# A change to a kernel

A Trainium2 kernel in raw Bass for eight cores. Each change is traced through the code before it is run; then its result is given, and at the end why.

## The inputs

From the reference program:

~~~python
kernel_name = 'mk_prb_d1_jaxref_1024_f3efc2'
def setup_inputs(seed: int = 0):
    np.random.seed(seed)
    _w = jnp.asarray
    def _L0_attn_setup():
        import jax, jax.numpy as jnp
        import numpy as np
        NUM_HEADS = 16
        DIM = 1024
        HARMONICS = 32
        B, L = (2, 2048)
        def holo_linear(x, basis, phase, amp):
            resonance = jnp.einsum('bli,hi->blh', x, basis)
            w = amp * jnp.cos(phase)
            return jnp.einsum('blh,oh->blo', resonance, w)
        key = jax.random.key(seed)
        ks = jax.random.split(key, 13)
        two_pi = 2.0 * np.pi
        def make_proj(k0, k1):
            basis = jax.random.normal(k0, (HARMONICS, DIM), dtype=jnp.float32)
            basis = basis / jnp.linalg.norm(basis, axis=1, keepdims=True)
            phase = jax.random.normal(k1, (DIM, HARMONICS), dtype=jnp.float32) * two_pi
            amp = jnp.ones((DIM, HARMONICS), dtype=jnp.float32) / HARMONICS
            return (basis, phase, amp)
        x = jax.random.normal(ks[0], (B, L, DIM), dtype=jnp.float32)
        bq, pq, aq = make_proj(ks[1], ks[2])
        bk, pk, ak = make_proj(ks[3], ks[4])
        bv, pv, av = make_proj(ks[5], ks[6])
        bo, po, ao = make_proj(ks[7], ks[8])
        return {'x': x, 'basis_q': bq, 'phase_q': pq, 'amp_q': aq, 'basis_k': bk, 'phase_k': pk, 'amp_k': ak, 'basis_v': bv, 'phase_v': pv, 'amp_v': av, 'basis_o': bo, 'phase_o': po, 'amp_o': ao}
    _L0_attn_in = _L0_attn_setup()
    def _L0_ffn_setup():
        import jax, jax.numpy as jnp
        import numpy as np
        B, S, D = (1, 2048, 1024)
        E, K, F = (8, 2, 1408)
        NS = 2
        SCALE = 2.5
        def _swiglu_mlp(x, wg, wu, wd):
            return jax.nn.silu(x @ wg) * (x @ wu) @ wd
        key = jax.random.key(seed)
        ks = jax.random.split(key, 8)
        s = 0.02
        return {'hidden_states': jax.random.normal(ks[0], (B, S, D), jnp.float32), 'gate_w': jax.random.normal(ks[1], (E, D), jnp.float32) * s, 'w_gate': jax.random.normal(ks[2], (E, D, F), jnp.float32) * s, 'w_up': jax.random.normal(ks[3], (E, D, F), jnp.float32) * s, 'w_down': jax.random.normal(ks[4], (E, F, D), jnp.float32) * s, 'sw_gate': jax.random.normal(ks[5], (D, F * NS), jnp.float32) * s, 'sw_up': jax.random.normal(ks[6], (D, F * NS), jnp.float32) * s, 'sw_down': jax.random.normal(ks[7], (F * NS, D), jnp.float32) * s}
    _L0_ffn_in = _L0_ffn_setup()
    _d = {
        "L0_attn_x": _L0_attn_in["x"],
        "L0_attn_basis_q": _L0_attn_in["basis_q"],
        "L0_attn_phase_q": _L0_attn_in["phase_q"],
        "L0_attn_amp_q": _L0_attn_in["amp_q"],
        "L0_attn_basis_k": _L0_attn_in["basis_k"],
        "L0_attn_phase_k": _L0_attn_in["phase_k"],
        "L0_attn_amp_k": _L0_attn_in["amp_k"],
        "L0_attn_basis_v": _L0_attn_in["basis_v"],
        "L0_attn_phase_v": _L0_attn_in["phase_v"],
        "L0_attn_amp_v": _L0_attn_in["amp_v"],
        "L0_attn_basis_o": _L0_attn_in["basis_o"],
        "L0_attn_phase_o": _L0_attn_in["phase_o"],
        "L0_attn_amp_o": _L0_attn_in["amp_o"],
        "L0_ffn_gate_w": _L0_ffn_in["gate_w"],
        "L0_ffn_w_gate": _L0_ffn_in["w_gate"],
        "L0_ffn_w_up": _L0_ffn_in["w_up"],
        "L0_ffn_w_down": _L0_ffn_in["w_down"],
        "L0_ffn_sw_gate": _L0_ffn_in["sw_gate"],
        "L0_ffn_sw_up": _L0_ffn_in["sw_up"],
        "L0_ffn_sw_down": _L0_ffn_in["sw_down"],
    }
    _x0 = _d["L0_attn_x"]
    _d["L0_attn_x"] = jax.random.normal(jax.random.fold_in(jax.random.key(seed), 1), (8, 2048, 1024), dtype=_x0.dtype)
    del _x0
    return _d
~~~

## The kernel

This version passes the check below. Parts that the changes do not touch are left out, as marked.

~~~python
import numpy as np
from contextlib import ExitStack
import concourse.bass as bass
import concourse.mybir as mybir
from concourse.bass_utils import run_bass_kernel_spmd
F32 = mybir.dt.float32
BF16 = mybir.dt.bfloat16
I32 = mybir.dt.int32
AF = mybir.ActivationFunctionType
ALU = mybir.AluOpType
AX = mybir.AxisListType.X
T = 2048
D = 1024
NC8 = 8
NT = 16
NTG = 4
NHEAD = 16
HARM = 32
E = 8
NFM = 11
NMOE = E * NFM
NFS = 22
NHID = NMOE + NFS
GSZ = 4
BIG = 100.0
EPS_LN = 1e-5
TWO_PI = 6.283185307179586
HALF_PI = 1.5707963267948966
INV_2PI = 1.0 / TWO_PI
PI_LO = 3.1415925
FBLK = ((0, 512), (512, 512), (1024, 384))
MT = NT
WPIECES = ((0, 1), (2, 3), (4,), (5,))
NG = NHEAD // 4
STEPS = [(qb, g, kc, pr) for qb in range(NTG) for g in range(NG)
         for kc in range(NT) for pr in range(2)]
NSTEP = len(STEPS)
NUNIT = NFS * NTG
FILL0, FILL1 = 30, 500
WDA = 8
def blocks_done(s):
    return max(0, min(4 * NUNIT, (s + 1 - FILL0) * 4 * NUNIT // (FILL1 - FILL0)))
def units_at(s, part):
    return [q // 4 for q in range(blocks_done(s - 1), blocks_done(s)) if q % 4 == part]
C_BQ, C_BK, C_BV, C_BO, C_GW, C_PH, C_AM, NPAR = 0, 256, 512, 768, 1024, 1088, 2112, 3136
SEM_NAMES = (
# ... lines 47 to 52 left out
    "t_st", "a_exp", "t_pv", "v_pv", "v_rn", "t_ro", "a_ro",
    "dws0", "dws1", "dwd", "t_xg", "a_th", "v_h", "t_xu", "v_gl",
    "dxa", "dxb", "t_dn", "v_o", "doa", "dob",
    "t_g", "t_u", "t_gt", "t_x0", "t_x1", "t_y", "a_si", "a_x0", "a_x1", "a_y",
    "v_g", "v_gt", "v_y", "d_g0", "g_scd", "dwe0", "dwe1",
) + tuple(f"d_g1_{e}" for e in range(8)) + tuple(f"d_sc_{e}" for e in range(8))
def build_nc():
    nc = bass.Bass("TRN2", target_bir_lowering=False)
    x_h = nc.dram_tensor("x", [T, D], F32, kind="ExternalInput")
    par_h = nc.dram_tensor("par", [128, NPAR], F32, kind="ExternalInput")
    w_gate_h = nc.dram_tensor("w_gate", [E, D, 1408], F32, kind="ExternalInput")
    w_up_h = nc.dram_tensor("w_up", [E, D, 1408], F32, kind="ExternalInput")
    w_down_h = nc.dram_tensor("w_down", [E, 1408, D], F32, kind="ExternalInput")
    sw_gate_h = nc.dram_tensor("sw_gate", [D, 2816], F32, kind="ExternalInput")
    sw_up_h = nc.dram_tensor("sw_up", [D, 2816], F32, kind="ExternalInput")
    sw_down_h = nc.dram_tensor("sw_down", [2816, D], F32, kind="ExternalInput")
    out_h = nc.dram_tensor("out", [T, D], F32, kind="ExternalOutput")
    xn_d = nc.dram_tensor("xn_d", [T, D], BF16, kind="Internal")
    list_d = nc.dram_tensor("list_d", [128 * 128, 2], F32, kind="Internal")
    def sb(name, shape, dtype, stack, side=None):
        if side is None:
            return stack.enter_context(nc.sbuf_tensor(name, shape, dtype))
        return stack.enter_context(nc.sbuf_tensor(name, shape, dtype, side=side))
    def pt(name, shape, dtype, stack):
        return stack.enter_context(nc.psum_tensor(name, shape, dtype))
# ... lines 78 to 87 left out
    list_sb = sb("list_sb", [128, 256], F32, so)
    tok_idx = sb("tok_idx", [128, 128], I32, so)
    ntile = sb("ntile", [128, 8], I32, so)
    w_bd = sb("w_bd", [128, D], BF16, so)
    reso4 = sb("reso4", [128, T], BF16, so)
    st1 = ExitStack()
    sb("scratch_gap", [128, 2 * T], BF16, st1)
    w_bf = sb("w_bf", [128, 4 * 256], BF16, st1)
    w_am = sb("w_am", [32, 512], BF16, st1)
    basq = sb("basq", [128, NC8 * HARM], BF16, st1)
# ... lines 98 to 150 left out
    g_all = sb("g_all", [128, NFS * T], BF16, st_g)
# ... lines 152 to 170 left out
    hg = [sb(f"hg{b}", [128, 512], F32, st_a) for b in range(2)]
# ... lines 172 to 174 left out
    p_f = [pt(f"p_f{b}", [128, 512], F32, st2p) for b in range(2)]
# ... lines 176 to 184 left out
    st4.close()
    st_g.close()
    st5 = ExitStack()
    xg0 = sb("xg0", [128, D], BF16, st5)
    xg1 = [sb(f"xg1_{b}", [128, D], BF16, st5) for b in range(2)]
    xgT0 = [sb(f"xgT0_{b}", [128, D], BF16, st5) for b in range(2)]
    xgT1 = [sb(f"xgT1_{b}", [128, D], BF16, st5) for b in range(2)]
    silu = [sb(f"silu{b}", [128, 512], BF16, st5) for b in range(2)]
    g_tm = [sb(f"g_tm{b}", [128, 1408], BF16, st5) for b in range(2)]
    gT = [sb(f"gT{b}", [128, 1408], BF16, st5) for b in range(2)]
    y_sb = [sb(f"y_sb{b}", [128, D], F32, st5) for b in range(2)]
    weg, weu, wed = [], [], []
    for b in range(2):
        side = "right" if b == 0 else None
        weg.append(sb(f"weg{b}", [128, NC8 * 1408], BF16, st5, side=side))
        weu.append(sb(f"weu{b}", [128, NC8 * 1408], BF16, st5, side=side))
        wed.append(sb(f"wed{b}", [128, NFM * D], BF16, st5))
    st5p = ExitStack()
    p_g = [pt(f"p_g{b}", [128, 512], F32, st5p) for b in range(2)]
    p_u = [pt(f"p_u{b}", [128, 512], F32, st5p) for b in range(2)]
    p_y = [pt(f"p_y{b}", [128, 512], F32, st5p) for b in range(2)]
    p_gt = pt("p_gt", [128, 1024], BF16, st5p)
    p_xt = pt("p_xt", [128, 1024], BF16, st5p)
    st5p.close()
    st5.close()
    so.close()
    def v3(th):
        return th.ap().rearrange("p (i e) -> p i e", e=8)
    def b3(th16):
        return bass.AP(th16, 0, [[16, 128], [1, 16], [0, 8]])
    def fm(th, c, tg):
        return th[:, c * T + tg * 512: c * T + tg * 512 + 512]
    def expert_tiles(eng, count, tile, rest):
        def go(t):
            tile(t)
            if t + 1 < MT:
                with eng.If_cmp(count, t + 1, "IS_GT"):
                    go(t + 1)
                with eng.Else():
                    rest(t + 1)
            else:
                rest(MT)
        go(0)
    def tile_counts(eng):
        regs = [eng.alloc_register(f"nt{e}_{eng.engine.name}") for e in range(E)]
        for e in range(E):
            eng.reg_load(regs[e], ntile[0:1, e:e + 1])
        return regs
    def slot_col(th, e, t, w=1):
        return th[:, (e * MT + t) * w:(e * MT + t + 1) * w]
    def weight_piece(e, j):
        b = e % 2
        if j < 4:
            dst, src = (weg[b], w_gate_h) if j < 2 else (weu[b], w_up_h)
            c0 = (j % 2) * 4
            return (dst.ap()[:, c0 * 1408:(c0 + 4) * 1408].rearrange("p (c f) -> p c f", c=4),
                    src[e, c0 * 128:(c0 + 4) * 128, :].rearrange("(c p) f -> p c f", p=128))
        f0, f1 = (0, 6) if j == 4 else (6, NFM)
        return (wed[b].ap()[:, f0 * D:f1 * D].rearrange("p (c f) -> p c f", c=f1 - f0),
                w_down_h[e, f0 * 128:f1 * 128, :].rearrange("(c p) f -> p c f", p=128))
    def wd_chunk(f):
        return (wd_a, f * D) if f < WDA else (wd_b, (f - WDA) * D)
    def tensor_program(te, S):
# ... lines 248 to 334 left out
        def scores(s):
            qb, g, kc, pr = STEPS[s]
            if s >= 2:
                te.wait_ge(S["a_exp"], s - 1)
            for j in range(2):
                r0 = 32 * (2 * pr + j)
                mm = te.matmul(p_s[pr][:, j * 512:(j + 1) * 512],
                               resk4[r0:r0 + 32, kc * 128:(kc + 1) * 128],
                               qp[r0:r0 + 32, g * T + qb * 512:g * T + qb * 512 + 512],
                               start=True, stop=True)
            mm.then_inc(S["t_st"], 1)
# ... lines 346 to 361 left out
        def gate_up_block(q):
# ... lines 363 to 370 left out
            elif part == 2 and m >= 1:
                te.wait_ge(S["v_gl"], m)
            ws = ws_g if part < 2 else ws_u
            for c in range(4 * (part % 2), 4 * (part % 2) + 4):
# ... lines 375 to 397 left out
        for tg in range(NTG):
# ... lines 399 to 407 left out
            mm.then_inc(S["t_ro"], 1)
        te.wait_ge(S["dwd"], 16)
        for i in range(NT):
            if i >= 2:
                te.wait_ge(S["v_o"], i - 1)
            for f in range(NFS):
                if i == 0 and f == WDA:
                    te.wait_ge(S["dwd"], 48)
                wd, off = wd_chunk(f)
                for half in range(2):
                    te.matmul(p_o[i % 2][:, half * 512:half * 512 + 512],
                              g_all[:, f * T + i * 128:f * T + i * 128 + 128],
                              wd[:, off + half * 512:off + half * 512 + 512],
                              start=(f == 0), stop=False)
            if i % 4 == 0:
                te.wait_ge(S["a_ro"], i // 4 + 1)
            for half in range(2):
                mm = te.matmul(p_o[i % 2][:, half * 512:half * 512 + 512],
                               reso4[:, i * 128:(i + 1) * 128],
                               w_bd[:, half * 512:half * 512 + 512], start=False, stop=True)
            mm.then_inc(S["t_dn"], 1)
        counts = tile_counts(te)
        te.wait_ge(S["v_o"], NT)
        def x_transposes(bank, src, done):
            for c in range(NC8):
                mm = te.transpose(bank[:, c * 128:(c + 1) * 128], src[:, c * 128:(c + 1) * 128],
                                  ident_bf[:])
            mm.then_inc(done, 1)
        te.wait_ge(S["d_g0"], 16)
        x_transposes(p_gt, xg0, S["t_x0"])
        for e in range(E):
            b = e % 2
            k0 = e * MT
            def tile(t):
                k = k0 + t
                if t == 0:
                    te.wait_ge(S["dwe0"] if b == 0 else S["dwe1"], 96 * (e // 2 + 1))
                    te.wait_ge(S["a_x0"], e + 1)
                    xT = xgT0[b]
                else:
                    te.wait_ge(S["a_x1"], 15 * e + t)
                    xT = xgT1[t % 2]
                def gate_up(blk):
                    n = 3 * k + blk
                    f0, fn = FBLK[blk]
                    if n >= 2:
                        te.wait_ge(S["a_si"], max(n - 1, 3 * k0))
                    for c in range(NC8):
                        mm = te.matmul(p_g[n % 2][:, 0:fn], xT[:, c * 128:(c + 1) * 128],
                                       weg[b][:, c * 1408 + f0:c * 1408 + f0 + fn],
                                       start=(c == 0), stop=(c == NC8 - 1))
                    mm.then_inc(S["t_g"], 1)
                    if n >= 2:
                        te.wait_ge(S["v_g"], max(n - 1, 3 * k0))
                    for c in range(NC8):
                        mm = te.matmul(p_u[n % 2][:, 0:fn], xT[:, c * 128:(c + 1) * 128],
                                       weu[b][:, c * 1408 + f0:c * 1408 + f0 + fn],
                                       start=(c == 0), stop=(c == NC8 - 1))
                    mm.then_inc(S["t_u"], 1)
                def g_transposes(blk, bank):
                    te.wait_ge(S["v_g"], 3 * k + blk + 1)
                    f0, fn = FBLK[blk]
                    for q in range(fn // 128):
                        mm = te.transpose(bank[:, q * 128:(q + 1) * 128],
                                          g_tm[k % 2][:, f0 + q * 128:f0 + (q + 1) * 128],
                                          ident_bf[:])
                    mm.then_inc(S["t_gt"], 1)
                def down(lo, hi):
                    for f in range(lo, hi):
                        for half in range(2):
                            mm = te.matmul(p_y[half][:, :], gT[k % 2][:, f * 128:(f + 1) * 128],
                                           wed[b][:, f * D + half * 512:f * D + half * 512 + 512],
                                           start=(f == 0), stop=(f == NFM - 1))
                            if f == NFM - 1:
                                mm.then_inc(S["t_y"], 1)
                gate_up(0)
                gate_up(1)
                if k >= 1:
                    te.wait_ge(S["v_gt"], 3 * k)
                if t >= 1:
                    te.wait_ge(S["a_x0"], min(e + 2, E))
                g_transposes(0, p_gt)
                gate_up(2)
                if k >= 1:
                    te.wait_ge(S["a_x1"], 15 * e + t)
                g_transposes(1, p_xt)
                te.wait_ge(S["v_gt"], 3 * k + 1)
                if k >= 1:
                    te.wait_ge(S["a_y"], k)
                    te.wait_ge(S["v_y"], k)
                down(0, 4)
                g_transposes(2, p_gt)
                te.wait_ge(S["v_gt"], 3 * k + 2)
                down(4, 8)
                if t + 1 < MT:
                    te.wait_ge(S[f"d_g1_{e}"], 16 * (t + 1))
                    x_transposes(p_xt, xg1[(t + 1) % 2], S["t_x1"])
                te.wait_ge(S["v_gt"], 3 * k + 3)
                if t == 0 and e + 1 < E:
                    te.wait_ge(S["d_g0"], 16 * (e + 2))
                    x_transposes(p_gt, xg0, S["t_x0"])
                down(8, NFM)
            def rest(n):
                te.wait_ge(S["t_y"], 2 * (k0 + n))
                if n < MT:
                    te.sem_inc(S["t_g"], 3 * (MT - n))
                    te.sem_inc(S["t_u"], 3 * (MT - n))
                    te.sem_inc(S["t_gt"], 3 * (MT - n))
                    te.sem_inc(S["t_y"], 2 * (MT - n))
                if n < MT - 1:
                    te.sem_inc(S["t_x1"], MT - 1 - n)
            expert_tiles(te, counts[e], tile, rest)
    def vector_program(v, S):
        own = 0
        def chain(inst):
            nonlocal own
            own += 1
            inst.then_inc(S["v_self"], 1)
# ... lines 526 to 532 left out
        def stats(i):
            b = i % 2
            v.wait_ge(S[f"dx{i % 4}"], 16 * (i // 4 + 1))
            chain(v.bn_stats(bst[b][:, 0:6], x_tm[i % 4][:, 0:512]))
            chain(v.bn_stats(bst[b][:, 6:12], x_tm[i % 4][:, 512:1024]))
            v.wait_ge(S["v_self"], own)
            v.bn_aggr(mv[b][:], bst[b][:]).then_inc(S["v_bn"], 1)
        def rstd_nbias(i):
            b = i % 2
            v.wait_ge(S["a_sd"], i + 1)
            if i >= 2:
                v.wait_ge(S["a_xn"], i - 1)
            chain(v.reciprocal(rstd[b][:], std[b][:]))
            v.wait_ge(S["v_self"], own)
            v.tensor_scalar(nbias[b][:], mv[b][:, 0:1], rstd[b][:], -1.0, ALU.mult,
                            ALU.mult).then_inc(S["v_nb"], 1)
        v.wait_ge(S["d_par"], 16)
        P = par[:, C_PH:C_PH + 1024]
# ... lines 551 to 567 left out
        v.tensor_scalar(cw_t[:], cw_t[:], PI_LO, -PI_LO, ALU.min,
                        ALU.max).then_inc(S["v_cwred"], 1)
        def col(c0, n):
            return par[:, c0:c0 + NC8 * n].rearrange("p (c h) -> p c h", c=NC8)
# ... lines 572 to 575 left out
        for dst, c0 in ((bask4, C_BK), (baso4, C_BO)):
# ... lines 577 to 582 left out
        v.tensor_copy(rhs_v[:, :, 8:16],
                      gwd.ap().rearrange("p (c h) -> p c h", c=NC8)).then_inc(S["v_params"], 1)
        v.wait_ge(S["a_sin"], 1)
        v.tensor_tensor(w_bf[:], cw_f[:], par[:, C_AM:C_AM + 1024],
                        ALU.mult).then_inc(S["v_w"], 1)
        stats(0)
        rstd_nbias(0)
# ... lines 590 to 597 left out
        def logits_out(i):
            v.wait_ge(S["t_g8"], i + 1)
            v.tensor_reduce(lg_all[:, i * 8:(i + 1) * 8],
                            bass.AP(p_g8[i % 2], 0, [[512, 128], [1, 8], [8, 2]]), AX, ALU.add)
            v.tensor_copy(resv[:, i * HARM:(i + 1) * HARM],
                          p_g8[i % 2][:, 16:48]).then_inc(S["v_lg"], 1)
        def project_out(tg):
            v.wait_ge(S["t_k"], tg + 1)
            v.tensor_copy(resk4[:, tg * 512:(tg + 1) * 512], p_q[0][:, :]).then_inc(S["v_k"], 1)
            for g in (0, 2):
                v.wait_ge(S["t_qp"], 4 * tg + g + 1)
                v.tensor_copy(qp[:, g * T + tg * 512:g * T + tg * 512 + 512],
                              p_q[0][:, :]).then_inc(S["v_qp"], 1)
            v.wait_ge(S["v_k"], tg + 1)
            chain(v.tensor_reduce(colmax[:, 4 + tg:5 + tg], resk4[:, tg * 512:(tg + 1) * 512], AX,
                                  ALU.max, apply_absolute_value=True))
        def q_max(tg):
            v.wait_ge(S["a_qp"], 2 * (tg + 1))
            v.wait_ge(S["v_qp"], 2 * (tg + 1))
            chain(v.tensor_reduce(
                colmax[:, tg:tg + 1],
                bass.AP(qp, tg * 512, [[NG * T, 128], [T, NG], [1, 512]]),
                mybir.AxisListType.XY, ALU.max, apply_absolute_value=True))
# ... lines 621 to 647 left out
        v.tensor_reduce(cm2[:], colmax.ap().rearrange("p (k t) -> p k t", k=2), AX,
                        ALU.max).then_inc(S["v_cm"], 1)
        v.wait_ge(S["t_cm"], 1)
        chain(v.tensor_reduce(mrow[:, 0:2], p_g8[0][0:1, 0:256].rearrange("p (k t) -> p k t", k=2),
                              AX, ALU.max))
        v.wait_ge(S["v_self"], own)
        v.tensor_tensor(mval[:], mrow[:, 0:1], mrow[:, 1:2], ALU.mult).then_inc(S["v_mval"], 1)
        v.wait_ge(S["t_bb"], 1)
        v.tensor_single_scalar(bias128[:], p_g8[0][:, 256:257], -4.0,
                               ALU.mult).then_inc(S["v_bias"], 1)
        v.wait_ge(S["v_lg"], NT)
        chain(v.tensor_reduce(m16[:], v3(lg_all), AX, ALU.max))
# ... lines 660 to 717 left out
        v.tensor_tensor(slot_ent.ap().rearrange("p (i e w) -> p i e w", e=8, w=2)[:, :, :, 1],
                        v3(comb_all), b3(rw16), ALU.mult).then_inc(S["v_comb"], 1)
        v.wait_ge(S["t_rk"], 2)
        chain(v.tensor_copy(rank[:], p_f[0][:, 0:128]))
# ... lines 722 to 731 left out
        chain(v.tensor_tensor(rank[:], rank[:], spos[:], ALU.subtract))
        v.tensor_single_scalar(ntile[:], nrow_i[:], 1, ALU.max).then_inc(S["v_nt"], 1)
        v.wait_ge(S["v_self"], own)
        chain(v.tensor_tensor(rank[:], rank[:], msk[:], ALU.mult))
# ... lines 736 to 750 left out
        def swish(m):
            b = m % 2
            v.wait_ge(S["a_th"], m + 1)
            if m >= 2:
                v.wait_ge(S["v_gl"], m - 1)
            v.scalar_tensor_tensor(hg[b][:], th[b][:], 1.0, p_f[0][:, :], ALU.add,
                                   ALU.mult).then_inc(S["v_h"], 1)
        def swiglu(m):
            b, f, tg = m % 2, m // NTG, m % NTG
            v.wait_ge(S["t_xu"], m + 1)
            v.wait_ge(S["v_h"], m + 1)
            v.scalar_tensor_tensor(g_all[:, f * T + tg * 512:f * T + tg * 512 + 512], hg[b][:],
                                   0.5, p_f[1][:, :], ALU.mult,
                                   ALU.mult).then_inc(S["v_gl"], 1)
        def take_pair(n, pr):
            r0 = 64 * pr
            v.wait_ge(S["t_pv"], 32 * n + 31 + pr)
            if n >= 1:
                v.wait_ge(S["v_rn"], n)
            v.tensor_copy(r_sb[r0:r0 + 64, :], p_pv[pr][r0:r0 + 64, :]).then_inc(S["v_pv"], 1)
            v.tensor_copy(z_sb[r0:r0 + 64, :],
                          p_pv[pr][64 - r0:128 - r0, :]).then_inc(S["v_pv"], 1)
        def invert(n, part):
            v.wait_ge(S["v_pv"], 4 * n + 4)
            if n >= 1:
                v.wait_ge(S["v_rn"], n)
            chain(v.reciprocal(rz[:, part * 128:part * 128 + 128],
                               z_sb[:, part * 128:part * 128 + 128]))
        def normalise(n):
            qb, g = n // NG, n % NG
            v.wait_ge(S["v_self"], own)
            v.wait_ge(S["t_pv"], 32 * n + 32)
            v.tensor_tensor(qp[:, g * T + qb * 512:g * T + qb * 512 + 512], r_sb[:], rz[:],
                            ALU.mult).then_inc(S["v_rn"], 1)
        v.wait_ge(S["dxn0"], 128)
        v.wait_ge(S["dxn1"], 128)
# ... lines 787 to 803 left out
        for i in range(NT):
            b = i % 2
            v.wait_ge(S["dxa"] if b == 0 else S["dxb"], 16 * (i // 2 + 1))
            if i >= 2:
                v.wait_ge(S["doa"] if b == 0 else S["dob"], 16 * (i // 2))
            v.wait_ge(S["t_dn"], i + 1)
            v.tensor_tensor(o4[b][:], x4[b][:], p_o[b][:, :], ALU.add).then_inc(S["v_o"], 1)
        counts = tile_counts(v)
        for e in range(E):
            k0 = e * MT
            def tile(t):
                k = k0 + t
                def glu(blk):
                    n = 3 * k + blk
                    f0, fn = FBLK[blk]
                    v.wait_ge(S["t_u"], n + 1)
                    v.wait_ge(S["a_si"], n + 1)
                    if blk == 0 and k >= 2:
                        v.wait_ge(S["t_gt"], max(3 * (k - 1), 3 * k0))
                    v.scalar_tensor_tensor(g_tm[k % 2][:, f0:f0 + fn], silu[n % 2][:, 0:fn],
                                           list_sb[:, 2 * k + 1:2 * k + 2],
                                           p_u[n % 2][:, 0:fn],
                                           ALU.mult, ALU.mult).then_inc(S["v_g"], 1)
                def g_copy(blk, bank):
                    f0, fn = FBLK[blk]
                    v.wait_ge(S["t_gt"], 3 * k + blk + 1)
                    if blk == 0 and k >= 2:
                        v.wait_ge(S["t_y"], max(2 * (k - 1), 2 * k0))
                    v.tensor_copy(gT[k % 2][:, f0:f0 + fn], bank[:, 0:fn]).then_inc(S["v_gt"], 1)
                glu(0)
                glu(1)
                g_copy(0, p_gt)
                glu(2)
                g_copy(1, p_xt)
                g_copy(2, p_gt)
                v.wait_ge(S["t_y"], 2 * k + 2)
                if t >= 2:
                    v.wait_ge(S[f"d_sc_{e}"], 16 * (t - 1))
                elif e >= 1:
                    v.wait_ge(S["g_scd"], e)
                v.tensor_copy(y_sb[k % 2][:, 512:1024], p_y[1][:, :]).then_inc(S["v_y"], 1)
            def rest(n):
                v.wait_ge(S["v_y"], k0 + n)
                if n < MT:
                    v.sem_inc(S["v_g"], 3 * (MT - n))
                    v.sem_inc(S["v_gt"], 3 * (MT - n))
                    v.sem_inc(S["v_y"], MT - n)
            expert_tiles(v, counts[e], tile, rest)
    def scalar_program(s, S):
        s.dma_start(par[:, :], par_h[:, :]).then_inc(S["d_par"], 16)
        s.wait_ge(S["v_cwred"], 1)
        s.activation(cw_f[:], cw_t[:], AF.Sin, scale=-1.0).then_inc(S["a_sin"], 1)
        def evict(i):
            b = i % 2
            s.wait_ge(S["t_th"], i + 1)
            s.activation(xnh_fm.ap().rearrange("p (c t) -> p c t", c=NC8)
                         [:, :, i * 128:(i + 1) * 128],
                         p_th[b].ap().rearrange("p (c t) -> p c t", c=NC8),
                         AF.Copy).then_inc(S["a_fm"], 1)
            s.wait_ge(S["t_tl"], i + 1)
            if i >= 2:
                s.wait_ge(S["t_g8"], i - 1)
            s.activation(xnl_t[b][:], p_tl[b][:, :], AF.Copy).then_inc(S["a_xl"], 1)
        def project_out(tg):
            s.wait_ge(S["t_rq"], tg + 1)
            if tg >= 2:
                s.wait_ge(S["t_qp"], 4 * (tg - 1))
            s.activation(resq[tg % 2][:], p_q[1][0:HARM, :], AF.Copy).then_inc(S["a_rq"], 1)
            for g in (1, 3):
                s.wait_ge(S["t_qp"], 4 * tg + g + 1)
                s.activation(qp[:, g * T + tg * 512:g * T + tg * 512 + 512], p_q[1][:, :],
                             AF.Copy).then_inc(S["a_qp"], 1)
        def std_dev(i):
            s.wait_ge(S["v_bn"], i + 1)
            if i >= 2:
                s.wait_ge(S["v_nb"], i - 1)
            s.activation(std[i % 2][:], mv[i % 2][:, 1:2], AF.Sqrt,
                         bias=epsln[:]).then_inc(S["a_sd"], 1)
# ... lines 882 to 913 left out
        for tg in range(NTG):
# ... lines 915 to 917 left out
        s.wait_ge(S["v_nt"], 1)
        counts = tile_counts(s)
        s.wait_ge(S["v_o"], NT)
        s.wait_ge(S["t_x0"], 1)
        s.activation(xgT0[0][:], p_gt[:, :], AF.Copy).then_inc(S["a_x0"], 1)
        for e in range(E):
            k0 = e * MT
            def tile(t):
                k = k0 + t
                for blk, (f0, fn) in enumerate(FBLK):
                    n = 3 * k + blk
                    s.wait_ge(S["t_g"], n + 1)
                    if n >= 2:
                        s.wait_ge(S["v_g"], max(n - 1, 3 * k0))
                    s.activation(silu[n % 2][:, 0:fn], p_g[n % 2][:, 0:fn],
                                 AF.Silu).then_inc(S["a_si"], 1)
                if t + 1 < MT:
                    s.wait_ge(S["t_x1"], 15 * e + t + 1)
                    if k >= 1:
                        s.wait_ge(S["t_u"], 3 * k)
                    s.activation(xgT1[(t + 1) % 2][:], p_xt[:, :], AF.Copy).then_inc(S["a_x1"], 1)
                if t == 0 and e + 1 < E:
                    s.wait_ge(S["t_x0"], e + 2)
                    s.activation(xgT0[(e + 1) % 2][:], p_gt[:, :], AF.Copy).then_inc(S["a_x0"], 1)
                s.wait_ge(S["t_y"], 2 * k + 1)
                if t >= 2:
                    s.wait_ge(S[f"d_sc_{e}"], 16 * (t - 1))
                elif e >= 1:
                    s.wait_ge(S["g_scd"], e)
                s.activation(y_sb[k % 2][:, 0:512], p_y[0][:, :], AF.Copy).then_inc(S["a_y"], 1)
            def rest(n):
                s.wait_ge(S["a_y"], k0 + n)
                if n < MT:
                    s.sem_inc(S["a_si"], 3 * (MT - n))
                    s.sem_inc(S["a_y"], MT - n)
                if n < MT - 1:
                    s.sem_inc(S["a_x1"], MT - 1 - n)
            expert_tiles(s, counts[e], tile, rest)
    def gpsimd_program(g, S):
        g.iota(iota2d[:, :], [[1, 128]], channel_multiplier=-1,
               allow_small_or_imprecise_dtypes=True).then_inc(S["g_iota"], 1)
# ... lines 959 to 964 left out
        def load_pair(p):
            b = p % 2
            for ws, src in ((ws_g[b], sw_gate_h), (ws_u[b], sw_up_h)):
                g.dma_start(ws.ap().rearrange("p (c f) -> p c f", c=NC8),
                            src[:, p * 256:(p + 1) * 256].rearrange("(c p) f -> p c f", p=128)
                            ).then_inc(S[f"dws{b}"], 16)
        def load_down(dst, f0, f1):
            g.dma_start(dst.rearrange("p (c f) -> p c f", c=f1 - f0),
                        sw_down_h[f0 * 128:f1 * 128, :].rearrange("(c p) f -> p c f", p=128)
                        ).then_inc(S["dwd"], 16)
        def scatter_slots(j0, j1):
            for j in range(j0, j1):
                g.indirect_dma_start(list_d[:, :],
                                     bass.IndirectOffsetOnAxis(ap=slot_addr[:, j:j + 1], axis=0),
                                     slot_ent[:, 2 * j:2 * j + 2], None).then_inc(S["d_ls"], 16)
        load_pair(0)
        load_pair(1)
# ... lines 982 to 984 left out
        scatter_slots(0, 32)
        for p in range(2, NFS // 2):
            g.wait_ge(S["t_xu"], 8 * (p - 1))
            load_pair(p)
            if p < 5:
                scatter_slots(32 * (p - 1), 32 * p)
        g.wait_ge(S["t_xu"], NUNIT)
        load_down(wd_b[:, 0:7 * D], WDA, WDA + 7)
        load_down(wd_b[:, 7 * D:14 * D], WDA + 7, NFS)
        g.wait_ge(S["v_rn"], NTG * NG)
        g.wait_ge(S["t_ro"], NTG)
        for j in range(4):
            dst, src = weight_piece(0, j)
            g.dma_start(dst, src).then_inc(S["dwe0"], 16)
        g.wait_ge(S["t_dn"], NT)
        g.wait_ge(S["v_idx"], 1)
        g.wait_ge(S["dxn0"], 128)
        g.wait_ge(S["dxn1"], 128)
        g.indirect_dma_start(xg0[:, :], None, xn_d[:, :],
                             bass.IndirectOffsetOnAxis(ap=slot_col(tok_idx, 0, 0), axis=0)
                             ).then_inc(S["d_g0"], 16)
        for j in (4, 5):
            dst, src = weight_piece(0, j)
            g.dma_start(dst, src).then_inc(S["dwe0"], 16)
        counts = tile_counts(g)
        g.wait_ge(S["v_o"], NT)
        g.wait_ge(S["doa"], 128)
        g.wait_ge(S["dob"], 128)
        for e in range(E):
            k0 = e * MT
            landed = S["dwe1"] if e % 2 == 0 else S["dwe0"]
            def load_next(t):
                if e + 1 < E:
                    for j in WPIECES[t]:
                        dst, src = weight_piece(e + 1, j)
                        g.dma_start(dst, src).then_inc(landed, 16)
            def tile(t):
                k = k0 + t
                if t + 1 < MT:
                    if k >= 1:
                        g.wait_ge(S["t_x1"], 15 * e + max(t - 1, 0))
                    g.indirect_dma_start(
                        xg1[(t + 1) % 2][:, :], None, xn_d[:, :],
                        bass.IndirectOffsetOnAxis(ap=slot_col(tok_idx, e, t + 1), axis=0)
                    ).then_inc(S[f"d_g1_{e}"], 16)
                if t == 0 and e + 1 < E:
                    g.wait_ge(S["t_x0"], e + 1)
                    g.indirect_dma_start(
                        xg0[:, :], None, xn_d[:, :],
                        bass.IndirectOffsetOnAxis(ap=slot_col(tok_idx, e + 1, 0), axis=0)
                    ).then_inc(S["d_g0"], 16)
                if t == 0 and e >= 1:
                    g.wait_ge(S["t_y"], 2 * k0)
                if t < len(WPIECES):
                    load_next(t)
                g.wait_ge(S["a_y"], k + 1)
                g.wait_ge(S["v_y"], k + 1)
                if t >= 1:
                    g.wait_ge(S[f"d_sc_{e}"], 16 * t)
                g.indirect_dma_start(
                    out_h[:, :], bass.IndirectOffsetOnAxis(ap=slot_col(tok_idx, e, t), axis=0),
                    y_sb[k % 2][:, :], None, compute_op=ALU.add).then_inc(S[f"d_sc_{e}"], 16)
            def rest(n):
                for t in range(n, len(WPIECES)):
                    load_next(t)
                g.wait_ge(S[f"d_sc_{e}"], 16 * n)
                g.sem_inc(S["g_scd"], 1)
            expert_tiles(g, counts[e], tile, rest)
    def sync_program(sy, S):
        for i in range(4):
            sy.dma_start(x_tm[i][:, :], x_h[i * 128:(i + 1) * 128, :]).then_inc(S[f"dx{i}"], 16)
        for i in range(NT):
            sy.wait_ge(S["v_xnh"], i + 1)
            sy.dma_start(xn_d[i * 128:(i + 1) * 128, :], xnh_tm[i % 2][:, :]
                         ).then_inc(S[f"dxn{i % 2}"], 16)
            if i + 4 < NT:
                sy.wait_ge(S["a_xn"], i + 1)
                sy.dma_start(x_tm[i % 4][:, :], x_h[(i + 4) * 128:(i + 5) * 128, :]
                             ).then_inc(S[f"dx{i % 4}"], 16)
        sy.wait_ge(S["d_ls"], 128 * 16)
        sy.dma_start(list_sb[:, :], list_d.ap().rearrange("(p r) w -> p (r w)", p=128)
                     ).then_inc(S["d_list"], 16)
        sy.wait_ge(S["t_xu"], NUNIT)
        for i in range(2):
            sy.dma_start(x4[i][:, :], x_h[i * 128:(i + 1) * 128, :]
                         ).then_inc(S["dxa"] if i == 0 else S["dxb"], 16)
        for i in range(NT):
            b = i % 2
            sy.wait_ge(S["v_o"], i + 1)
            if i + 2 < NT:
                sy.dma_start(x4[b][:, :], x_h[(i + 2) * 128:(i + 3) * 128, :]
                             ).then_inc(S["dxa"] if b == 0 else S["dxb"], 16)
            sy.dma_start(out_h[i * 128:(i + 1) * 128, :], o4[b][:, :]
                         ).then_inc(S["doa"] if b == 0 else S["dob"], 16)
        sy.wait_ge(S["doa"], 16 * (NT // 2))
        sy.wait_ge(S["dob"], 16 * (NT // 2))
    with ExitStack() as st_sem:
        S = {nm: st_sem.enter_context(nc.semaphore(nm)) for nm in SEM_NAMES}
# ... lines 1083 to 1089 left out
_NC_CACHE = None
def kernel(**inputs):
    global _NC_CACHE
    if _NC_CACHE is None:
        _NC_CACHE = build_nc()
# ... lines 1095 to 1104 left out
    def f32(name):
        return np.asarray(inputs["L0_attn_" + name], dtype=np.float32)
    def chunked(a, n):
        return a.reshape(NC8, 128, n).transpose(1, 0, 2).reshape(128, NC8 * n)
    def quarters(a):
        return a.reshape(4, 256, HARM).transpose(0, 2, 1).reshape(128, 256)
# ... lines 1111 to 1124 left out
~~~

## The check

Each version is built for the chip and then run in the instruction-level simulator with its race detector on. The run must end, and the outputs must be finite and agree with the reference within bounds. A version can fail by a data race, a semaphore race, a deadlock, NaN or inf, wrong values, a read of memory that it has not written, or a refusal by the build. The simulator fills memory that was never written with NaN and refuses most reads of bytes that still belong to an earlier tile.

## Change 1, to the kernel above

~~~diff
--- before.py
+++ after.py
@@ -30,6 +30,7 @@
 PI_LO = 3.1415925
 FBLK = ((0, 512), (512, 512), (1024, 384))
 MT = NT
+NEAR = 5
 WPIECES = ((0, 1), (2, 3), (4,), (5,))
 NG = NHEAD // 4
 STEPS = [(qb, g, kc, pr) for qb in range(NTG) for g in range(NG)
@@ -54,8 +55,9 @@
     "dws0", "dws1", "dwd", "t_xg", "a_th", "v_h", "t_xu", "v_gl",
     "dxa", "dxb", "t_dn", "v_o", "doa", "dob",
     "t_g", "t_u", "t_gt", "t_x0", "t_x1", "t_y", "a_si", "a_x0", "a_x1", "a_y",
-    "v_g", "v_gt", "v_y", "d_g0", "g_scd", "dwe0", "dwe1",
-) + tuple(f"d_g1_{e}" for e in range(8)) + tuple(f"d_sc_{e}" for e in range(8))
+    "v_g", "v_gt", "v_y", "d_g00", "d_g01", "d_g1", "d_g2", "g_scd",
+    "dwg0", "dwg1", "dwu0", "dwu1", "dwd0", "dwd1",
+) + tuple(f"d_gr_{e}" for e in range(8)) + tuple(f"d_sc_{e}" for e in range(8))
 def build_nc():
     nc = bass.Bass("TRN2", target_bir_lowering=False)
     x_h = nc.dram_tensor("x", [T, D], F32, kind="ExternalInput")
@@ -91,7 +93,6 @@
     w_bd = sb("w_bd", [128, D], BF16, so)
     reso4 = sb("reso4", [128, T], BF16, so)
     st1 = ExitStack()
-    sb("scratch_gap", [128, 2 * T], BF16, st1)
     w_bf = sb("w_bf", [128, 4 * 256], BF16, st1)
     w_am = sb("w_am", [32, 512], BF16, st1)
     basq = sb("basq", [128, NC8 * HARM], BF16, st1)
@@ -185,20 +186,21 @@
     st4.close()
     st_g.close()
     st5 = ExitStack()
-    xg0 = sb("xg0", [128, D], BF16, st5)
-    xg1 = [sb(f"xg1_{b}", [128, D], BF16, st5) for b in range(2)]
+    wed = [sb("wed0", [128, NFM * D], BF16, st5)]
+    xg0 = [sb(f"xg0_{b}", [128, D], BF16, st5) for b in range(2)]
+    xgn = [None] + [sb(f"xgn{b}", [128, D], BF16, st5) for b in (1, 2)]
+    xgr = [sb(f"xgr{b}", [128, D], BF16, st5) for b in range(2)]
     xgT0 = [sb(f"xgT0_{b}", [128, D], BF16, st5) for b in range(2)]
     xgT1 = [sb(f"xgT1_{b}", [128, D], BF16, st5) for b in range(2)]
     silu = [sb(f"silu{b}", [128, 512], BF16, st5) for b in range(2)]
     g_tm = [sb(f"g_tm{b}", [128, 1408], BF16, st5) for b in range(2)]
     gT = [sb(f"gT{b}", [128, 1408], BF16, st5) for b in range(2)]
     y_sb = [sb(f"y_sb{b}", [128, D], F32, st5) for b in range(2)]
-    weg, weu, wed = [], [], []
-    for b in range(2):
-        side = "right" if b == 0 else None
-        weg.append(sb(f"weg{b}", [128, NC8 * 1408], BF16, st5, side=side))
-        weu.append(sb(f"weu{b}", [128, NC8 * 1408], BF16, st5, side=side))
-        wed.append(sb(f"wed{b}", [128, NFM * D], BF16, st5))
+    weg = [sb("weg0", [128, NC8 * 1408], BF16, st5, side="right")]
+    weu = [sb("weu0", [128, NC8 * 1408], BF16, st5, side="right")]
+    weg.append(sb("weg1", [128, NC8 * 1408], BF16, st5))
+    weu.append(sb("weu1", [128, NC8 * 1408], BF16, st5))
+    wed.append(sb("wed1", [128, NFM * D], BF16, st5))
     st5p = ExitStack()
     p_g = [pt(f"p_g{b}", [128, 512], F32, st5p) for b in range(2)]
     p_u = [pt(f"p_u{b}", [128, 512], F32, st5p) for b in range(2)]
@@ -214,17 +216,44 @@
         return bass.AP(th16, 0, [[16, 128], [1, 16], [0, 8]])
     def fm(th, c, tg):
         return th[:, c * T + tg * 512: c * T + tg * 512 + 512]
-    def expert_tiles(eng, count, tile, rest):
-        def go(t):
+    def expert_tiles(eng, e, count, tile, rest):
+        def at(mark):
+            return f"{eng.engine.name}_e{e}_{mark}"
+        tile(0)
+        for t in range(1, NEAR):
+            eng.br_cmp(count, t, at(f"t{t}"), at(f"r{t}"), "IS_GT")
+            nc.switch_bb(at(f"t{t}"))
             tile(t)
-            if t + 1 < MT:
-                with eng.If_cmp(count, t + 1, "IS_GT"):
-                    go(t + 1)
-                with eng.Else():
-                    rest(t + 1)
-            else:
-                rest(MT)
-        go(0)
+        eng.br_cmp(count, NEAR, at("far"), at(f"r{NEAR}"), "IS_GT")
+        for n in (NEAR, NEAR - 1):
+            nc.switch_bb(at(f"r{n}"))
+            rest(n)
+            eng.br(at("join"))
+        nc.switch_bb(at("join"))
+        def far_tiles():
+            for n in range(1, NEAR - 1):
+                nc.switch_bb(at(f"r{n}"))
+                rest(n)
+                eng.br(at("join"))
+            nc.switch_bb(at("far"))
+            for t in range(NEAR, MT):
+                tile(t)
+                if t + 1 < MT:
+                    eng.br_cmp(count, t + 1, at(f"t{t + 1}"), at(f"r{t + 1}"), "IS_GT")
+                    nc.switch_bb(at(f"t{t + 1}"))
+            rest(MT)
+            eng.br(at("join"))
+            for n in range(NEAR + 1, MT):
+                nc.switch_bb(at(f"r{n}"))
+                rest(n)
+                eng.br(at("join"))
+        return far_tiles
+    def far_tail(eng, far):
+        done = f"{eng.engine.name}_end"
+        eng.br(done)
+        for far_tiles in far:
+            far_tiles()
+        nc.switch_bb(done)
     def tile_counts(eng):
         regs = [eng.alloc_register(f"nt{e}_{eng.engine.name}") for e in range(E)]
         for e in range(E):
@@ -416,7 +445,7 @@
                 wd, off = wd_chunk(f)
                 for half in range(2):
                     te.matmul(p_o[i % 2][:, half * 512:half * 512 + 512],
-                              g_all[:, f * T + i * 128:f * T + i * 128 + 128],
+                              g_all[:, (i * NFS + f) * 128:(i * NFS + f + 1) * 128],
                               wd[:, off + half * 512:off + half * 512 + 512],
                               start=(f == 0), stop=False)
             if i % 4 == 0:
@@ -433,15 +462,16 @@
                 mm = te.transpose(bank[:, c * 128:(c + 1) * 128], src[:, c * 128:(c + 1) * 128],
                                   ident_bf[:])
             mm.then_inc(done, 1)
-        te.wait_ge(S["d_g0"], 16)
-        x_transposes(p_gt, xg0, S["t_x0"])
+        te.wait_ge(S["d_g00"], 16)
+        x_transposes(p_gt, xg0[0], S["t_x0"])
+        far = []
         for e in range(E):
             b = e % 2
             k0 = e * MT
-            def tile(t):
+            def tile(t, e=e, k0=k0, b=b):
                 k = k0 + t
                 if t == 0:
-                    te.wait_ge(S["dwe0"] if b == 0 else S["dwe1"], 96 * (e // 2 + 1))
+                    te.wait_ge(S[f"dwg{b}"], 32 * (e // 2 + 1))
                     te.wait_ge(S["a_x0"], e + 1)
                     xT = xgT0[b]
                 else:
@@ -459,6 +489,8 @@
                     mm.then_inc(S["t_g"], 1)
                     if n >= 2:
                         te.wait_ge(S["v_g"], max(n - 1, 3 * k0))
+                    if t == 0 and blk == 0:
+                        te.wait_ge(S[f"dwu{b}"], 32 * (e // 2 + 1))
                     for c in range(NC8):
                         mm = te.matmul(p_u[n % 2][:, 0:fn], xT[:, c * 128:(c + 1) * 128],
                                        weu[b][:, c * 1408 + f0:c * 1408 + f0 + fn],
@@ -495,19 +527,25 @@
                 if k >= 1:
                     te.wait_ge(S["a_y"], k)
                     te.wait_ge(S["v_y"], k)
+                if t == 0:
+                    te.wait_ge(S[f"dwd{b}"], 32 * (e // 2 + 1))
                 down(0, 4)
                 g_transposes(2, p_gt)
                 te.wait_ge(S["v_gt"], 3 * k + 2)
                 down(4, 8)
                 if t + 1 < MT:
-                    te.wait_ge(S[f"d_g1_{e}"], 16 * (t + 1))
-                    x_transposes(p_xt, xg1[(t + 1) % 2], S["t_x1"])
+                    if t < 2:
+                        te.wait_ge(S[f"d_g{t + 1}"], 16 * (e + 1))
+                        x_transposes(p_xt, xgn[t + 1], S["t_x1"])
+                    else:
+                        te.wait_ge(S[f"d_gr_{e}"], 16 * (t - 1))
+                        x_transposes(p_xt, xgr[(t + 1) % 2], S["t_x1"])
                 te.wait_ge(S["v_gt"], 3 * k + 3)
                 if t == 0 and e + 1 < E:
-                    te.wait_ge(S["d_g0"], 16 * (e + 2))
-                    x_transposes(p_gt, xg0, S["t_x0"])
+                    te.wait_ge(S[f"d_g0{(e + 1) % 2}"], 16 * ((e + 1) // 2 + 1))
+                    x_transposes(p_gt, xg0[(e + 1) % 2], S["t_x0"])
                 down(8, NFM)
-            def rest(n):
+            def rest(n, e=e, k0=k0):
                 te.wait_ge(S["t_y"], 2 * (k0 + n))
                 if n < MT:
                     te.sem_inc(S["t_g"], 3 * (MT - n))
@@ -516,7 +554,8 @@
                     te.sem_inc(S["t_y"], 2 * (MT - n))
                 if n < MT - 1:
                     te.sem_inc(S["t_x1"], MT - 1 - n)
-            expert_tiles(te, counts[e], tile, rest)
+            far.append(expert_tiles(te, e, counts[e], tile, rest))
+        far_tail(te, far)
     def vector_program(v, S):
         own = 0
         def chain(inst):
@@ -759,9 +798,11 @@
             b, f, tg = m % 2, m // NTG, m % NTG
             v.wait_ge(S["t_xu"], m + 1)
             v.wait_ge(S["v_h"], m + 1)
-            v.scalar_tensor_tensor(g_all[:, f * T + tg * 512:f * T + tg * 512 + 512], hg[b][:],
-                                   0.5, p_f[1][:, :], ALU.mult,
-                                   ALU.mult).then_inc(S["v_gl"], 1)
+            v.scalar_tensor_tensor(
+                bass.AP(g_all, (4 * tg * NFS + f) * 128, [[NFS * T, 128], [NFS * 128, 4], [1, 128]]),
+                hg[b].ap().rearrange("p (i t) -> p i t", i=4), 0.5,
+                p_f[1].ap().rearrange("p (i t) -> p i t", i=4), ALU.mult,
+                ALU.mult).then_inc(S["v_gl"], 1)
         def take_pair(n, pr):
             r0 = 64 * pr
             v.wait_ge(S["t_pv"], 32 * n + 31 + pr)
@@ -809,9 +850,10 @@
             v.wait_ge(S["t_dn"], i + 1)
             v.tensor_tensor(o4[b][:], x4[b][:], p_o[b][:, :], ALU.add).then_inc(S["v_o"], 1)
         counts = tile_counts(v)
+        far = []
         for e in range(E):
             k0 = e * MT
-            def tile(t):
+            def tile(t, e=e, k0=k0):
                 k = k0 + t
                 def glu(blk):
                     n = 3 * k + blk
@@ -842,13 +884,14 @@
                 elif e >= 1:
                     v.wait_ge(S["g_scd"], e)
                 v.tensor_copy(y_sb[k % 2][:, 512:1024], p_y[1][:, :]).then_inc(S["v_y"], 1)
-            def rest(n):
+            def rest(n, e=e, k0=k0):
                 v.wait_ge(S["v_y"], k0 + n)
                 if n < MT:
                     v.sem_inc(S["v_g"], 3 * (MT - n))
                     v.sem_inc(S["v_gt"], 3 * (MT - n))
                     v.sem_inc(S["v_y"], MT - n)
-            expert_tiles(v, counts[e], tile, rest)
+            far.append(expert_tiles(v, e, counts[e], tile, rest))
+        far_tail(v, far)
     def scalar_program(s, S):
         s.dma_start(par[:, :], par_h[:, :]).then_inc(S["d_par"], 16)
         s.wait_ge(S["v_cwred"], 1)
@@ -920,9 +963,10 @@
         s.wait_ge(S["v_o"], NT)
         s.wait_ge(S["t_x0"], 1)
         s.activation(xgT0[0][:], p_gt[:, :], AF.Copy).then_inc(S["a_x0"], 1)
+        far = []
         for e in range(E):
             k0 = e * MT
-            def tile(t):
+            def tile(t, e=e, k0=k0):
                 k = k0 + t
                 for blk, (f0, fn) in enumerate(FBLK):
                     n = 3 * k + blk
@@ -945,14 +989,15 @@
                 elif e >= 1:
                     s.wait_ge(S["g_scd"], e)
                 s.activation(y_sb[k % 2][:, 0:512], p_y[0][:, :], AF.Copy).then_inc(S["a_y"], 1)
-            def rest(n):
+            def rest(n, e=e, k0=k0):
                 s.wait_ge(S["a_y"], k0 + n)
                 if n < MT:
                     s.sem_inc(S["a_si"], 3 * (MT - n))
                     s.sem_inc(S["a_y"], MT - n)
                 if n < MT - 1:
                     s.sem_inc(S["a_x1"], MT - 1 - n)
-            expert_tiles(s, counts[e], tile, rest)
+            far.append(expert_tiles(s, e, counts[e], tile, rest))
+        far_tail(s, far)
     def gpsimd_program(g, S):
         g.iota(iota2d[:, :], [[1, 128]], channel_multiplier=-1,
                allow_small_or_imprecise_dtypes=True).then_inc(S["g_iota"], 1)
@@ -991,48 +1036,50 @@
         g.wait_ge(S["t_xu"], NUNIT)
         load_down(wd_b[:, 0:7 * D], WDA, WDA + 7)
         load_down(wd_b[:, 7 * D:14 * D], WDA + 7, NFS)
+        def load_piece(e, j):
+            dst, src = weight_piece(e, j)
+            g.dma_start(dst, src).then_inc(S[f"dw{'gguudd'[2 * (j // 2)]}{e % 2}"], 16)
+        def gather(dst, e, t, done):
+            g.indirect_dma_start(dst[:, :], None, xn_d[:, :],
+                                 bass.IndirectOffsetOnAxis(ap=slot_col(tok_idx, e, t), axis=0)
+                                 ).then_inc(S[done], 16)
         g.wait_ge(S["v_rn"], NTG * NG)
         g.wait_ge(S["t_ro"], NTG)
         for j in range(4):
-            dst, src = weight_piece(0, j)
-            g.dma_start(dst, src).then_inc(S["dwe0"], 16)
-        g.wait_ge(S["t_dn"], NT)
+            load_piece(0, j)
+        g.wait_ge(S["t_dn"], 4)
+        for j in (4, 5):
+            load_piece(0, j)
+        g.wait_ge(S["t_dn"], 8)
         g.wait_ge(S["v_idx"], 1)
         g.wait_ge(S["dxn0"], 128)
         g.wait_ge(S["dxn1"], 128)
-        g.indirect_dma_start(xg0[:, :], None, xn_d[:, :],
-                             bass.IndirectOffsetOnAxis(ap=slot_col(tok_idx, 0, 0), axis=0)
-                             ).then_inc(S["d_g0"], 16)
-        for j in (4, 5):
-            dst, src = weight_piece(0, j)
-            g.dma_start(dst, src).then_inc(S["dwe0"], 16)
+        gather(xg0[0], 0, 0, "d_g00")
+        gather(xgn[1], 0, 1, "d_g1")
+        gather(xgn[2], 0, 2, "d_g2")
+        gather(xg0[1], 1, 0, "d_g01")
         counts = tile_counts(g)
         g.wait_ge(S["v_o"], NT)
         g.wait_ge(S["doa"], 128)
         g.wait_ge(S["dob"], 128)
+        far = []
         for e in range(E):
             k0 = e * MT
-            landed = S["dwe1"] if e % 2 == 0 else S["dwe0"]
-            def load_next(t):
+            def load_next(t, e=e):
                 if e + 1 < E:
                     for j in WPIECES[t]:
-                        dst, src = weight_piece(e + 1, j)
-                        g.dma_start(dst, src).then_inc(landed, 16)
-            def tile(t):
+                        load_piece(e + 1, j)
+            def tile(t, e=e, k0=k0, load_next=load_next):
                 k = k0 + t
-                if t + 1 < MT:
-                    if k >= 1:
-                        g.wait_ge(S["t_x1"], 15 * e + max(t - 1, 0))
-                    g.indirect_dma_start(
-                        xg1[(t + 1) % 2][:, :], None, xn_d[:, :],
-                        bass.IndirectOffsetOnAxis(ap=slot_col(tok_idx, e, t + 1), axis=0)
-                    ).then_inc(S[f"d_g1_{e}"], 16)
-                if t == 0 and e + 1 < E:
+                if t == 0 and e + 2 < E:
                     g.wait_ge(S["t_x0"], e + 1)
-                    g.indirect_dma_start(
-                        xg0[:, :], None, xn_d[:, :],
-                        bass.IndirectOffsetOnAxis(ap=slot_col(tok_idx, e + 1, 0), axis=0)
-                    ).then_inc(S["d_g0"], 16)
+                    gather(xg0[e % 2], e + 2, 0, f"d_g0{e % 2}")
+                if t in (1, 2) and e + 1 < E:
+                    g.wait_ge(S["t_x1"], 15 * e + t)
+                    gather(xgn[t], e + 1, t, f"d_g{t}")
+                if 1 <= t and t + 2 < MT:
+                    g.wait_ge(S["t_x1"], 15 * e + (t if t >= 3 else 0))
+                    gather(xgr[t % 2], e, t + 2, f"d_gr_{e}")
                 if t == 0 and e >= 1:
                     g.wait_ge(S["t_y"], 2 * k0)
                 if t < len(WPIECES):
@@ -1044,12 +1091,21 @@
                 g.indirect_dma_start(
                     out_h[:, :], bass.IndirectOffsetOnAxis(ap=slot_col(tok_idx, e, t), axis=0),
                     y_sb[k % 2][:, :], None, compute_op=ALU.add).then_inc(S[f"d_sc_{e}"], 16)
-            def rest(n):
+            def rest(n, e=e, k0=k0, load_next=load_next):
                 for t in range(n, len(WPIECES)):
                     load_next(t)
+                if n <= 2 and e + 1 < E:
+                    g.wait_ge(S["t_x1"], 15 * (e + 1))
+                    for t in range(n, 3):
+                        g.wait_ge(S[f"d_g{t}"], 16 * (e + 1))
+                        gather(xgn[t], e + 1, t, f"d_g{t}")
+                ahead = min(n - 1, MT - 3)
+                if ahead >= 1:
+                    g.wait_ge(S[f"d_gr_{e}"], 16 * ahead)
                 g.wait_ge(S[f"d_sc_{e}"], 16 * n)
                 g.sem_inc(S["g_scd"], 1)
-            expert_tiles(g, counts[e], tile, rest)
+            far.append(expert_tiles(g, e, counts[e], tile, rest))
+        far_tail(g, far)
     def sync_program(sy, S):
         for i in range(4):
             sy.dma_start(x_tm[i][:, :], x_h[i * 128:(i + 1) * 128, :]).then_inc(S[f"dx{i}"], 16)
~~~

### Trace

1. Hunks in order.
- `NEAR = 5`.
- Semaphores: `d_g0`, `dwe0/1`, `d_g1_e` give way to `d_g00/01`, `d_g1`, `d_g2`, `dwg/dwu/dwd{0,1}`, `d_gr_e`.
- `scratch_gap` (2·T·2 = 8192 B) leaves `st1`.
- `st5`: `wed0` first, then `xg0[0..1]`, `xgn[1..2]`, `xgr[0..1]`; six gather tiles instead of three.
- `expert_tiles` uses `br_cmp`/`switch_bb`; `far_tail` emits the cold blocks.
- `g_all` turns token-tile-major, in the down matmul and in `swiglu`.
- TensorE: split weight waits, new transpose sources.
- Closures bind `e`, `k0`, `b` by default argument.
- GpSimd: `load_piece`, `gather`, early issue at `t_dn` 4 and 8, new waits in `tile` and `rest`.

2. Control flow. Count 1: `tile(0)`, branch to `r1`, emitted in `far_tiles` (n = 1..3). Count 4: `r4`; count 5: `r5`; both inline. Count 6: `far`, `tile(5)`, compare with 6, `r6` (n = 6..15). Count 16: `tile(15)`, `rest(16)`. Every target is emitted once and every block ends in a branch; `far_tail` jumps to `_end` first. The deferred closures use only bound values. The Trainium skill does not say how `br_cmp` treats forward labels.

3. `g_all` layout. `swiglu` writes at (4·tg·22+f)·128 with step 2816, count 4: token tile i = 4tg+j lands at (i·22+f)·128, which is what the matmul reads. Last element: tg=3, f=21: 36480 + 8448 + 127 = 45055 < 45056. Dim 0 steps one row, `NFS*T`. `p_f[1]` is the only PSUM input. Writer and reader agree.

4. Early writes into `st5`, which follows `st_g.close()`. If `wed0` begins where `g_all` began, it covers bytes 0..22528. One token tile is 22·128·2 = 5632 B, four tiles 22528 B. `g.wait_ge(S["t_dn"], 4)` passes after the last matmul of tile 3, and the Trainium skill ("PSUM — Partial Sum Buffer") states that matmuls complete in program order, so tiles 0..3 are read out. The four first gathers fill `xg0[0..1]`, `xgn[1..2]`, bytes 22528..30720, tiles 4 and 5, after `t_dn` ≥ 8 (free up to 45056). The allocations that fix the base addresses are left out, so the effect of dropping `scratch_gap` cannot be computed. `weg0`/`weu0` keep their right-side order and their waits.

5. Space. `st5` grows by 3·2048 = 6144 B; the total cannot be formed.

6. Weight semaphores. `'gguudd'[2*(j//2)]` gives g, g, u, u, d, d; two pieces make 32 per expert, and the waits are 32·(e//2+1). Pieces for e+2 on `dwg{b}` are issued in GpSimd `tile(0)` of e+1, after `g.wait_ge(S["t_y"], 2 * k0)`, which follows all TensorE work of expert e, its waits included. The u and d pieces come later on that queue. Each wait equals the full issued count.

7. `d_g00/01` and `xg0`. `xg0[e%2]` is refilled for e+2 after `t_x0` ≥ e+1, the transposes that read it for expert e. e=0: `t_x0` ≥ 1 follows TensorE's `d_g00` ≥ 16, so the step to 32 is ordered. TensorE at e=1 waits `d_g00` ≥ 16·(1+1) = 32; e=6 waits `d_g01` ≥ 64: prologue plus gathers at e=1,3,5 give 64. Sound.

8. `xgn[t]`, `d_g1/2`. GpSimd `tile(t)` waits `t_x1` ≥ 15e+t, the transposes of `xgn[t]` in TensorE `tile(t-1)`, which follow `d_g{t}` ≥ 16(e+1). In `rest(1)`, `t_x1` ≥ 15(e+1) comes from TensorE's `sem_inc` after `t_y`, and `d_g2` ≥ 16(e+1) covers the unread gather. No cycle: TensorE's `rest` needs only its own matmuls.

9. `xgr` buffers. GpSimd t=1 writes `xgr[1]` (tile 3), t=2 `xgr[0]` (tile 4), t=3 `xgr[1]` (tile 5). TensorE `tile(2)` reads `xgr[1]` and raises `t_x1` to 15e+3, which GpSimd t=3 awaits before overwriting. Across experts, `t_x1` ≥ 15e and the `ahead` wait close reuse: n=4 issued three gathers and waits 48; n=16 issued 13 (t+2 < 16) and waits 208. Buffer reuse holds, provided the fill waits mean what they claim.

10. Does `te.wait_ge(S[f"d_gr_{e}"], 16 * (t - 1))` name one gather? At TensorE t=2 it waits 16 for gather A (GpSimd t=1, `xgr[1]`). Gather B (GpSimd t=2, `xgr[0]`) increments the same semaphore. Its guard is `t_x1` ≥ 15e + 0, because `t if t >= 3 else 0`. For e < 7 the preceding line waits `t_x1` ≥ 15e+2, raised in TensorE `tile(1)`. The GpSimd waits between A and B are `a_y`, `v_y` ≥ k0+2 (TensorE `tile(1)` done) and `d_sc_e` ≥ 16. None depends on TensorE `tile(2)`, and none waits on `d_gr_e`.

11. Is A complete by `d_sc_e` ≥ 16? That count belongs to the scatter of tile 0, issued before A. The scatter of tile 1, issued after A, is awaited only at the end of GpSimd `tile(2)`, after B. So A and B may be in flight together while TensorE's wait for 16 is still ahead: it sits after `down(4, 8)` in `tile(2)`, and B issues about when `tile(1)` drains. The Trainium skill ("DMA: Bandwidth & Descriptors") states that with two DMAs in flight on one semaphore the later one's engine completions can fill the count before the earlier one has landed. The value 16 can therefore be met by a mix of A and B.

12. Same pattern further on. Gather C (GpSimd t=3) waits `t_x1` ≥ 15e+3, after TensorE's wait for 16 but before its wait for 32 in `tile(3)`. The earlier code guarded the gather for tile t+1 and awaited it one tile closer: its second gather on `d_g1_e` followed `a_y` ≥ k0+1, which comes after `down(8, NFM)` of `tile(0)` and so after TensorE's wait for 16. The deeper prefetch loses that ordering.

13. Is the path taken? Top-2 of 8 experts over 2048 tokens gives about 512 tokens per expert, 4 or 5 tiles; some expert must have at least 4. With count ≥ 3, `tile(2)` runs on both engines, so step 10 is met, most probably at e=0.

14. Weighing. Layout, control flow and the weight, `xg0` and `xgn` semaphores close. The aliasing of step 4 closes if `wed0` starts at `g_all`'s base, which the four-tile match suggests; otherwise a data race would come earlier. The printed lines show an unordered increment of `d_gr_e` from gather B against TensorE's wait for 16, on every schedule. Its consequence, a transpose of a partly landed `xgr[1]`, comes after the wait. The forecast is a semaphore race on `d_gr_0`.

Verdict before the run: it fails with a semaphore race (chance of passing: 22 in 100).

### Result

The version failed with a semaphore race.

~~~text
SemaphoreRace: PE (I-7644) waits for semaphore $195 d_gr_0 >= 16, which can be met by Pool (I-31898) (incremented it to 16) and also by Pool (I-31912) (incremented it to 32): on hardware the wait may pass after either.
~~~

## Trying a fix

Steps 10 and 11 found this fault: the wait of PE (I-7644) is TensorE's `d_gr_0` >= 16; Pool (I-31898) is gather A, reaching 16, and Pool (I-31912) is gather B, reaching 32. A repair must order B after A's landing; a Pool wait does so without another semaphore.

~~~diff
--- before.py
+++ after.py
@@ -1080,4 +1080,6 @@
                 if 1 <= t and t + 2 < MT:
                     g.wait_ge(S["t_x1"], 15 * e + (t if t >= 3 else 0))
+                    if t >= 2:
+                        g.wait_ge(S[f"d_gr_{e}"], 16 * (t - 1))
                     gather(xgr[t % 2], e, t + 2, f"d_gr_{e}")
                 if t == 0 and e >= 1:
~~~

Gather t now issues after the previous t-1 gathers have landed, so each later increment is ordered after those TensorE counted. The added wait needs only DMAs already issued, so it adds no deadlock, and counts, buffers and the two-tile lead stay. Other gather and weight semaphores close on recount. The remaining risk is a hidden data race or a space fault from the early `wed0` and gather writes, whose base addresses rest on left-out lines. Chance of passing: 80 in 100.

The patched version passed the check.

The run confirms the patch, which was not run on a chip. It cures the fault: each `xgr` gather issues once the earlier ones of its expert have landed, and steps 10 and 12's waits are both covered. It gives up the overlap of two such gathers in flight, and Pool's later piece loads and scatter in that tile queue behind the added wait. The early loads into left-out addresses raised no complaint. The text before the run said that a repair must order B after A's landing. That was too strict: ordering B after TensorE's wait for 16, or giving each `xgr` buffer its own semaphore, would also remove this race. No other printed place needs mending.

## Why change 1 failed

The rule comes from the Trainium skill ("DMA: Bandwidth & Descriptors"): one semaphore per in-flight buffer, because a later DMA's engine completions can fill the count. By that page a chip could transpose a partly landed `xgr[1]`. In the starting kernel the second gather on `d_g1_e` followed `a_y` ≥ k0 + 1, which came after TensorE's wait for 16.

The trace in hindsight. Steps 10 and 11 decided it. Step 4 rested on left-out allocations when it placed `wed0` at the base of `g_all`; step 5 could not form the space total; step 2 left `br_cmp` with forward labels open. The patched version keeps those lines, and none of the three brought a fault in the build or the simulator; the pass does not by itself show where `wed0` begins. The second case in step 12, gather C against the wait for 32, is gone in the patched version, where gather C waits until `d_gr_e` is at least 32 before it issues.

To carry over. When a change deepens a DMA prefetch so that a second buffer is filled before the consumer has waited for the first, check whether both DMAs increment one semaphore; each increment beyond a wait's value must follow that wait or follow the increments that the wait counts, or each in-flight buffer needs its own semaphore.
